# A change to a kernel

A Trainium2 kernel in Tile. Each change is traced through the code before it is run; then its result is given, and at the end why.

## The inputs

From the reference program:

~~~python
kernel_name = 'mk_gnn_resnorm_d1_gnn_r8_718a2d'
~~~

The reference program's inputs, by name, type and shape:

~~~text
x: float32 [6250, 64]
src: int32 [206250]
dst: int32 [206250]
edge_attr_64: float32 [206250, 64]
L0_gnn_Wq: float32 [3, 64, 64]
L0_gnn_bq: float32 [3, 64]
L0_gnn_Wk: float32 [3, 64, 64]
L0_gnn_bk: float32 [3, 64]
L0_gnn_Wv: float32 [3, 64, 64]
L0_gnn_bv: float32 [3, 64]
L0_gnn_We: float32 [3, 64, 64]
L0_gnn_Ws: float32 [3, 64, 64]
L0_gnn_bs: float32 [3, 64]
L0_gnn_ln_gamma: float32 [2, 64]
L0_gnn_ln_beta: float32 [2, 64]
~~~

## The kernel

This version passes the check below. Parts that the changes do not touch are left out, as marked.

~~~python
from contextlib import ExitStack
import concourse.bass as bass
import concourse.tile as tile
from concourse import mybir
from concourse.bass import ds
from concourse.masks import make_identity
from concourse._compat import with_exitstack
F32 = mybir.dt.float32
I32 = mybir.dt.int32
BF16 = mybir.dt.bfloat16
FP16 = mybir.dt.float16
F32R = mybir.dt.float32r
# ... lines 13 to 20 left out
CH = T * P
# ... lines 22 to 25 left out
W = 32
BITS = 5
FAR = 2.0**100
GS = 4
LB = 4
TC = 6
CE = TC * P
HT = TC // 2
HE = HT * P
FB = 4
KB = 4
WB = 8
NW = 8
# ... lines 39 to 41 left out
CELLS = 2 * NW - 1
HALF = NW // 2
GC = 16
ROWS = 8
PICKS = ((8,), (12, 14), (12, 14))
# ... lines 47 to 68 left out
):
    nc = tc.nc
    N = out.shape[0]
    NB = x.shape[0] // P
    NC = dst.shape[0]
    GS = 4
    groups = [(g, min(GS, NB - g)) for g in range(0, NB, GS)]
    J = -(-NC * NB // P)
    const = ctx.enter_context(tc.tile_pool(name="const", bufs=1))
# ... lines 78 to 86 left out
    for i, (w, b) in enumerate(((Wv, bv), (Wk, bk), (Ws, bs))):
        cols = slice(i * D, (i + 1) * D)
        nc.sync.dma_start(wcat[:, :, cols], w.rearrange("l i o -> i l o"))
        nc.scalar.dma_start(bcat[:, :, cols], b.partition_broadcast(P))
# ... lines 91 to 121 left out
    with tc.tile_pool(name="plan", bufs=1) as plan:
        NK = -(-NC // P)
        rows = plan.tile([P, NK, CH], I32, name="rows")
# ... lines 125 to 128 left out
        for k in range(NK):
            n = min(P, NC - k * P)
            nc.sync.dma_start(rows[:n, k, :], dst[k * P : k * P + n, :])
            nc.vector.tensor_reduce(first[:n, k : k + 1], rows[:n, k, :], AX.X, ALU.min)
            nc.vector.tensor_reduce(last[:n, k : k + 1], rows[:n, k, :], AX.X, ALU.max)
# ... lines 134 to 178 left out
        pair = plan.tile([P, J], F32, name="pair")
        nc.gpsimd.iota(pair, pattern=[[1, J]], base=0, channel_multiplier=J, allow_small_or_imprecise_dtypes=True)
# ... lines 181 to 183 left out
        nc.vector.tensor_scalar(of_c, pair, shift[:, 0:1], None, ALU.add)
        for b in range(NB - 1):
            past = plan.tile([P, J], F32, tag="past", bufs=2, name="past")
            nc.vector.tensor_scalar(past, pair, end[:, b : b + 1], None, ALU.is_ge)
# ... lines 188 to 197 left out
    total = nc.values_load(
# ... lines 199 to 201 left out
        skip_runtime_bounds_check_because="a sum of NB counts of at most NC each",
# ... lines 203 to 218 left out
    for layer in range(L):
        table = dram.tile([NB * P, 2 * D], F32, name=f"table{layer}")
        with tc.tile_pool(name=f"node{layer}", bufs=2) as work:
# ... lines 222 to 253 left out
        with tc.tile_pool(name=f"ahead{layer}", bufs=1) as ahead, tc.tile_pool(name=f"edge{layer}", bufs=2) as work:
# ... lines 255 to 276 left out
            def attend(pipe, iv, loaded):
                feat, to, _ = loaded
# ... lines 279 to 294 left out
                p_s = ps("s")
                nc.tensor.matmul(p_s, q, featT, start=True, stop=True)
# ... lines 297 to 299 left out
                nc.vector.tensor_tensor_reduce(
                    out=score,
                    in0=p_s,
# ... lines 303 to 333 left out
        with tc.tile_pool(name=f"post{layer}", bufs=2) as work:
# ... lines 335 to 364 left out
    with tc.tile_pool(name="end", bufs=1) as work:
# ... lines 366 to 403 left out
):
    nc = tc.nc
    N = out.shape[0]
    NB = x.shape[0] // P
    tiles = dst.shape[0] * T
# ... lines 409 to 412 left out
    NK = -(-NC // P)
# ... lines 414 to 419 left out
    for g, n in groups:
        f = min(1.0, (g + n) * P / N)
        slack = 1.0 + 6.0 * (NC * CE * f * (1.0 - f)) ** 0.5 / CE
        done.append(min(NC, int(-(-f * NC // 1) + slack)))
# ... lines 424 to 428 left out
    const = ctx.enter_context(tc.tile_pool(name="const", bufs=1))
# ... lines 430 to 433 left out
    feats = ctx.enter_context(tc.tile_pool(name="feats", bufs=FB))
    tos = ctx.enter_context(tc.tile_pool(name="tos", bufs=2))
    turns = ctx.enter_context(tc.tile_pool(name="turns", bufs=1))
    ahead = ctx.enter_context(tc.tile_pool(name="ahead", bufs=3))
    work = ctx.enter_context(tc.tile_pool(name="work", bufs=2))
    small = ctx.enter_context(tc.tile_pool(name="small", bufs=3))
    gates = ctx.enter_context(tc.tile_pool(name="gates", bufs=4 * LB))
    nodes = ctx.enter_context(tc.tile_pool(name="nodes", bufs=2))
    early = ctx.enter_context(ExitStack())
    sorts = early.enter_context(tc.tile_pool(name="sorts", bufs=2))
    stock = [early.enter_context(tc.tile_pool(name="picks0", bufs=2))]
# ... lines 445 to 451 left out
    def placed(layer, k):
        return k < NT and (layer > 0 or k >= U0)
    def picked(layer, k):
        if not placed(layer, k) or k < LEAD[layer]:
# ... lines 456 to 469 left out
    def fetch(layer, k):
        c0, m = batches[k]
        feat = feats.tile([P, LB * TC * 2 * D], F32, name="feat")
        if layer or placed(layer, k):
            half = feat[:, LB * TC * D :]
            if layer and placed(layer, k):
# ... lines 476 to 481 left out
        if not placed(layer, k):
# ... lines 483 to 491 left out
    def depth(n):
        return [(n // 2 + 1 - pair) // 2 for pair in range(LB // 2)]
# ... lines 494 to 516 left out
        pending.extend((layer, k, c) for c in range(batches[k][1]))
    def release(layer, upto, copy=nc.vector.tensor_copy):
        while pending and pending[0][0] == layer and pending[0][1] * LB + pending[0][2] < upto:
            layer, k, c = pending.pop(0)
# ... lines 521 to 537 left out
    rows = [start[:, k * CE : (k + 1) * CE].bitcast(I32) for k in range(NK)]
    nc.vector.memset(rows[NK - 1], N)
    for k in range(NK):
# ... lines 541 to 543 left out
        nc.sync.dma_start(rows[k][:whole, :], dst[e0 : e0 + whole * CE].rearrange("(c e) -> c e", e=CE))
        if whole < n:
            e0 += whole * CE
            nc.sync.dma_start(
                rows[k][whole:n, : REST * P], dst[e0 : e0 + REST * P].rearrange("(c e) -> c e", e=REST * P)
# ... lines 549 to 585 left out
    def locate(k, m):
        half = HE // 2
        for i in range(4):
            at = slice(k * CE + i * half, k * CE + (i + 1) * half)
            room = nodes.tile([P, 2, GS, P], F32, name="w", bufs=1).rearrange("p h j c -> p (h j c)")
            place = room[:, :half]
            bits = room[:, half : half + (BITS + 1) * half // 2].bitcast(BF16)
# ... lines 593 to 615 left out
        for at in (j * (BITS + 1), P + j * W):
# ... lines 617 to 628 left out
    for k in range(NK):
        n = min(P, NC - k * P)
        nc.vector.tensor_reduce(span[:n, k, 0:1], rows[k][:n, :], AX.X, ALU.min)
        nc.vector.tensor_reduce(span[:n, k, 1:2], rows[k][:n, :], AX.X, ALU.max)
# ... lines 633 to 638 left out
    def mask_out(k):
        n = min(P, NC - k * P)
        nc.vector.tensor_scalar(
            start[:n, k * CE : (k + 1) * CE], rows[k][:n], float(N), span[:n, k, 0:1], ALU.min, ALU.subtract
        )
    eq = const.tile([D, L, P], F32, name="eq")
    be = const.tile([P, L], F32, name="be")
    def widen(i):
# ... lines 647 to 649 left out
        room = nodes.tile([P, GS * P], F32, name="qs", bufs=1)
        e, wqT = room[:D, :P], room[:D, P : P + D]
# ... lines 652 to 668 left out
    def judge():
        for _ in range(3):
# ... lines 671 to 707 left out
    left = const.tile([1, CELLS, 2 * GC], BF16, name="left")
# ... lines 709 to 718 left out
    def tools():
# ... lines 720 to 735 left out
            bound[:, 2:CELLS:2], ruler[:, : NW - 1], float(STEP), float(WB * P), ALU.mult, ALU.add
        )
        nc.vector.memset(left[:, 0], 0.0)
        at = [ident[:, i::W] for i in range(ROW_K + 1)]
        nc.vector.scalar_tensor_tensor(keyc[:, 0], at[ROW_H], float(P), at[ROW_P], ALU.mult, ALU.add)
        whole = small.tile([P, LB], F32, name="whole", bufs=1)
        nc.vector.scalar_tensor_tensor(whole, at[ROW_H], float(KB), at[ROW_K], ALU.mult, ALU.add)
        nc.vector.scalar_tensor_tensor(pickc[:, 0], whole, float(P), at[ROW_P], ALU.mult, ALU.add)
        nc.vector.tensor_copy(pickc[:, 1], at[ROW_K])
        for row in (keyc, pickc[:, 1:]):
            for j in range(2):
                nc.vector.tensor_copy(row[:, 1, j::2], row[:, 0, 1 - j :: 2])
        for stamp in stamps:
            nc.vector.memset(stamp, 0.0)
            nc.vector.memset(stamp[:, :, ROW_ONE], 1.0)
    marks = {}
    def mark(g):
        c0 = g * GC
        m = min(GC, NT * LB - c0)
        n = m * TC
        H = 2 * m
        k, r0 = c0 // P, c0 % P
        S = src_b[:, c0 * TC : c0 * TC + n]
        misc = sorts.tile([P, ROWS, GC * TC], BF16, name="misc")[:, :, :n]
        pos = sorts.tile([P, GC * TC], F32, name="pos")[:, :n]
        room = sorts.tile([P, NW + 2, GC * TC], F32, name="spare", bufs=1)
        spare = room[:, :, :n]
        wide = room[:, :NW].rearrange("p r c -> p (r c)")
        past = wide.bitcast(BF16).rearrange("p (q i h) -> p q i h", q=2 * NW, i=HT)[:, :, :, :H]
        ranks = wide.bitcast(FP16).rearrange("p (i q h) -> p i q h", q=2 * NW, i=HT)[:, :, :, :H]
        kinds = sorts.tile([P, CELLS, HT, 2 * GC], BF16, name="kinds", bufs=1)[:, :, :, :H]
        flags = sorts.tile([P, 4, GC * TC], BF16, name="flags", bufs=1)
        adds = flags.rearrange("p r (i h) -> p r i h", i=HT)[:, :, :, :H]
        sofar = small.tile([1, NW, 2 * GC], F32, name="sofar", bufs=1)[:, :, :H]
        by = "p (h i) -> p h i"
        across = "p (h i) -> p i h"
        r, u, v = spare[:, NW], spare[:, NW + 1], spare[:, 0]
        nc.vector.tensor_tensor(
            past,
            S.rearrange(across, i=HT).unsqueeze(1).to_broadcast([P, CELLS + 1, HT, H]),
            bound.unsqueeze(2).unsqueeze(3).to_broadcast([P, CELLS + 1, HT, H]),
            ALU.is_ge,
        )
        yield
        nc.vector.tensor_tensor(kinds, past[:, :CELLS], past[:, 1:], ALU.subtract)
# ... lines 781 to 786 stand in the diff
        over = left[:, :, :H]
        yield
        for w in range(NW):
            nc.vector.scalar_tensor_tensor(
                sofar[:, w], total[:, 2 * w], -float(QUOTA), over[:, 2 * w], ALU.add, ALU.add
            )
            if w < NW - 1:
                nc.vector.scalar_tensor_tensor(
                    over[:, 2 * w + 2], sofar[:, w], 0.0, total[:, 2 * w + 1], ALU.min, ALU.add
                )
            if w % 3 == 2:
                yield
# ... lines 799 to 811 stand in the diff
        nc.vector.tensor_tensor(ranks[:, :, :4], ranks[:, :, :4], ranks[:, :, 4:NW], ALU.add)
        nc.vector.tensor_tensor(ranks[:, :, :2], ranks[:, :, :2], ranks[:, :, 2:4], ALU.add)
        nc.vector.tensor_tensor(r.rearrange(across, i=HT), ranks[:, :, 0], ranks[:, :, 1], ALU.add)
        yield
        el, back = [flags[:, i, :n] for i in range(2)]
        nc.vector.tensor_scalar(el, r, float(QUOTA), None, ALU.is_lt)
        nc.vector.tensor_scalar(back, r, 0.0, None, ALU.is_lt)
        nc.vector.scalar_tensor_tensor(r, u, float(QUOTA), r, ALU.mult, ALU.add)
        which, turned = spare[:, 2].bitcast(I32), spare[:, 3]
        nc.vector.scalar_tensor_tensor(which, back, -1.0, u, ALU.mult, ALU.add)
        nc.vector.tensor_scalar(which, which, 1, None, ALU.bitwise_and)
        nc.vector.tensor_scalar(turned, which, -2.0 * QUOTA, float(QUOTA), ALU.mult, ALU.add)
        nc.vector.tensor_tensor(turned, turned, odd[:, :n], ALU.mult)
        nc.vector.tensor_tensor(r, r, turned, ALU.add)
        yield
        pa = ps("a")
        taken = pa[:, :n].rearrange(by, i=HT)
        ends_up = el.rearrange(by, i=HT)
# ... lines 830 to 835 stand in the diff
        wide = spare[:, 1]
        nc.scalar.copy(wide, el)
        nc.vector.copy_predicated(pos, wide.bitcast(I32), r)
        yield
        whole = [spare[:, 2 + i].bitcast(I32) for i in range(2)]
        nc.vector.scalar_tensor_tensor(v, u, -float(STEP), S, ALU.mult, ALU.add)
        nc.vector.scalar_tensor_tensor(whole[1], back, float(STEP), v, ALU.mult, ALU.add)
        nc.scalar.copy(whole[0], S)
        nc.vector.copy_predicated(whole[0], wide.bitcast(I32), whole[1])
        nc.vector.tensor_scalar(whole[1], whole[0], P - 1, None, ALU.bitwise_and)
        nc.scalar.copy(misc[:, ROW_P - 1], whole[1])
        yield
        shift_by = P.bit_length() - 1
        other = [u.bitcast(I32), r.bitcast(I32)]
        nc.vector.tensor_scalar(other[0], whole[0], shift_by + KB.bit_length() - 1, None, ALU.logical_shift_right)
        nc.scalar.copy(misc[:, ROW_H - 1], other[0])
        nc.vector.tensor_scalar(other[1], whole[0], shift_by, KB - 1, ALU.logical_shift_right, ALU.bitwise_and)
        nc.scalar.copy(misc[:, ROW_K - 1], other[1])
        yield
        pn = ps("a")
        w0 = r0 // W * W
        wide = min(W, NC - k * P - w0)
        place = pn[:, : TC * wide].rearrange("p (t c) -> p c t", t=TC)[:, r0 - w0 : r0 - w0 + m]
        for t in range(TC):
            nc.tensor.transpose(
                pn[:, t * wide : (t + 1) * wide],
# ... lines 862 to 867 stand in the diff
            nc.vector.tensor_scalar(row, v, 2.0**b, None, ALU.is_ge)
            if b:
                nc.vector.scalar_tensor_tensor(v, row, -(2.0**b), v, ALU.mult, ALU.add)
            if b == 2:
                yield
        marks[g] = misc, pos
        yield
    moved = set()
    crossed = set()
    class Part:
        def __init__(self, move, h, i):
            self.move, self.h, self.i = move, h, i
        def load(self):
            h = self.h
            self.raw = sorts.tile([P, 2, HT * D], F32, name="raw", bufs=5)
            e0 = (self.move.c0 + 2 * self.i) * CE
            mine = ea[e0 : e0 + 2 * CE].rearrange("(c h t p) d -> h p c t d", c=2, h=2, p=P)[h]
            for c in range(2):
                nc.sync.dma_start(self.raw[:, c].rearrange("p (t d) -> p t d", d=D), mine[:, c])
        def prepare(self, stage):
            def upper(whole):
                return whole.bitcast(BF16)[:, :, 1::2]
            if stage == 0:
                self.rest = sorts.tile([P, 2, HT * D], F32, name="rest", bufs=2)
                nc.vector.tensor_tensor(self.rest, self.raw, upper(self.raw), ALU.subtract)
            elif stage == 1:
                end = sorts.tile([P, 2, HT * D], BF16, name="end", bufs=2)
                nc.vector.tensor_tensor(end, self.rest, upper(self.rest), ALU.subtract)
                self.thirds = upper(self.raw), upper(self.rest), end
    class Move:
        def __init__(self, k, n):
            self.k, self.c0 = k, k * LB
            self.eT = [None, None]
            self.stamp = stamps[n % 2]
            self.hits = {}
            self.parts = [Part(self, h, i) for h in range(2) for i in range(2)]
        def impress(self):
            misc, self.pos = marks[self.c0 // GC]
            self.at = (self.c0 % GC) * TC
            spots = slice(self.at, self.at + LB * TC)
            nc.vector.tensor_copy(self.stamp[:, :, :BITS], misc[:, :BITS, spots].rearrange("p r c -> p c r"))
            nc.vector.tensor_copy(
                self.stamp[:, :, ROW_P : ROW_K + 1], misc[:, BITS:, spots].rearrange("p r c -> p c r")
            )
        def row(self, h, i, t):
# ... lines 913 to 917 left out
        def products(self, h, i, t):
            if not t:
                self.px = ps("x")
                if i:
                    self.pm = ps("m")
            for part in range(3):
                for j in range(2):
                    nc.tensor.matmul(
                        self.px[j * D : (j + 1) * D, :HE],
                        self.parts[2 * h + i].thirds[part][:, j, t * D : (t + 1) * D],
                        self.hits[h, 2 * i + j, t],
                        start=(t == 0 and part == 0),
                        stop=(t == HT - 1 and part == 2),
                    )
            if i:
                for c in range(LB):
                    nc.tensor.matmul(
                        self.pm[c * W : (c + 1) * W, :HE],
                        self.stamp[:, c * TC + h * HT + t, :],
                        self.hits.pop((h, c, t)),
                        start=(t == 0),
                        stop=(t == HT - 1),
                    )
            if t == HT - 1:
                self.drain(h, i)
        def drain(self, h, i):
            def halves(t):
# ... lines 945 to 947 left out
            if i:
                if not h:
                    self.to = sorts.tile([P, CE], BF16, name="to", bufs=1)
                nc.scalar.copy(halves(self.to), spread(self.pm))
            if not h:
                self.eT[i] = sorts.tile([P, CE], F32, name="eT")
            nc.scalar.copy(halves(self.eT[i]), spread(self.px))
# ... lines 955 to 957 left out
        def across(self, i, h):
# ... lines 959 to 963 left out
            if placed(0, self.k):
# ... lines 965 to 971 left out
            if not placed(0, self.k):
# ... lines 973 to 978 left out
        def shade(self, h):
# ... lines 980 to 982 left out
            cols = slice(h * HE, (h + 1) * HE)
            nc.tensor.matmul(pm[:, :HE], codeW, self.to[:, cols], start=True, stop=True)
            nc.scalar.copy(self.mask[:, cols], pm[:, :HE])
# ... lines 986 to 1029 left out
    def sorter():
# ... lines 1031 to 1034 left out
        for move in moves:
            g = move.c0 // GC
            if g not in [a for a, _ in marked]:
                marked.append((g, move))
# ... lines 1039 to 1044 left out
        yield from mark(marked.pop(0)[0])
# ... lines 1046 to 1050 left out
        opened.append(True)
        yield
        marking = iter(())
        for n, move in enumerate(moves):
            if marked and (n + 2 >= len(moves) or moves[n + 2] is marked[0][1]):
                marking = mark(marked.pop(0)[0])
            for s in range(n * 4 * HT, (n + 1) * 4 * HT):
                part, t = steps[s]
                if part is move.parts[3] and not t and n + 1 < len(moves):
                    for _ in marking if moves[n + 1].c0 // GC not in marks else ():
# ... lines 1061 to 1067 left out
                move.products(part.h, part.i, t)
# ... lines 1069 to 1084 left out
    held = []
    lacking = []
    def split(w, y):
        at = w % HALF * WB
# ... lines 1089 to 1100 left out
            yield
    SLOTS = NK * CE // (WB * D)
    def reload(layer):
        while held and (len(held) > 1 or not lacking):
            split(*held.pop(0))
        if not lacking:
            return
        w = lacking[0]
        if all((layer - 1, g) in written for g, _ in groups if g * P < w * STEP + WB * P):
            lacking.pop(0)
            y = start[:, w % SLOTS * WB * D :][:, : WB * D].rearrange("p (j d) -> p j d", d=D)
            nc.sync.dma_start(y, range_of(layer, w))
            held.append((w, y))
    class Picker:
        def __init__(self, layer):
            self.layer = layer
            self.room = 4 if layer else 2
            self.plan = {k: depth(picked(layer, k)) for k in range(len(batches)) if picked(layer, k)}
            self.todo = [(k, t) for k in self.plan for t in range(self.plan[k][0])]
            self.free = list(range(self.room))
            self.hots = {}
            self.which = {}
            self.quarter = 0
            self.swaps = []
            self.late = []
            self.ready = set(keys)
        def aim(self):
            while self.free and self.todo and (self.layer, self.todo[0][0]) in self.ready:
                k, t = self.todo.pop(0)
                n = 2 * sum(t < most for most in self.plan[k]) * P
                if k not in self.which:
                    m = NP * LB
                    which = small.tile([P, m, KB], F32, name="which", bufs=2)
                    nc.vector.tensor_tensor(
                        which,
                        kbs[:, k].rearrange("p v c -> p (v c)").unsqueeze(2).to_broadcast([P, m, KB]),
                        four[:, :KB].unsqueeze(1).to_broadcast([P, m, KB]),
                        ALU.is_equal,
                    )
                    self.which[k] = which
                at = self.free.pop(0)
                hot = stock[0].tile([P, NH, LB * P], F32R, name=f"hot{at}", bufs=1)[:, :, :n]
                first = t * LB * P
                for h in range(NH):
                    nc.vector.tensor_scalar(
# ... lines 1146 to 1153 stand in the diff
                nc.scalar.copy(spare, those[:, 0])
                nc.scalar.copy(those[:, 0], those[:, 1])
                nc.scalar.copy(those[:, 1], spare)
# ... lines 1157 to 1163 stand in the diff
            for b in range(1, KB):
                nc.vector.copy_predicated(
                    found,
                    which[:, first : first + 2, b].bitcast(I32).unsqueeze(2).to_broadcast([P, 2, D]),
                    px[:, :, b],
# ... lines 1169 to 1188 stand in the diff
                        those, b0 = parts[w // HALF], w % HALF * WB
                        for h in range(NH):
                            for i in range(2):
                                nc.tensor.matmul(
                                    px[:, v].rearrange("p b d -> p (b d)"),
                                    hot[:, h, (2 * pair + v) * P : (2 * pair + v + 1) * P],
                                    those[:, i, b0 + h * KB : b0 + (h + 1) * KB, :].rearrange("p b d -> p (b d)"),
# ... lines 1196 to 1204 stand in the diff
    def late():
        for g, n in groups + [(NB, 1)]:
            for h in range(2):
                nc.scalar.dma_start(
                    tables[h][g * P : (g + n) * P, :].rearrange("(b p) c -> p b c", p=P),
                    empty.unsqueeze(1).to_broadcast([P, n, R]),
                )
            if g == 0:
                nc.scalar.dma_start(ve[:D], Wv.rearrange("l i o -> i l o"))
                nc.scalar.dma_start(ve[D:P], We.rearrange("l i o -> i l o"))
                nc.scalar.dma_start(bvb, bv.partition_broadcast(P))
                nc.scalar.dma_start(gb[:, :, 0, :], gamma.partition_broadcast(P))
                nc.scalar.dma_start(gb[:, :, 1, :], beta.partition_broadcast(P))
            elif g // GS < L:
                widen(g // GS)
            yield
        for k in range(1, NK):
            mask_out(k)
            yield
        yield from locate(NK - 1, NC - (NK - 1) * P)
    def project(layer, g, n, y):
        pt = ps("a")
        for j in range(n):
            nc.tensor.transpose(pt[:D, j * P : (j + 1) * P], y[:, j, :], ident)
        xT = nodes.tile([D, GS * P], F32, name="xT", bufs=1)
        nc.vector.tensor_copy(xT[:, : n * P], pt[:D, : n * P])
        yield
        pe = ps("a")
        nc.tensor.matmul(pe[:, : n * P], eq[:, layer, :], xT[:, : n * P], start=True, stop=True)
        qs = nodes.tile([P, GS * P], F32, name="qs", bufs=1)
        nc.scalar.activation(qs[:, : n * P], pe[:, : n * P], AF.Identity, bias=be[:, layer : layer + 1])
        if layer:
            yield
        nc.sync.dma_start(qq[:, g * P : (g + n) * P], qs[:, : n * P])
        yield
        pk = ps("g")[:, : n * (D + 1)].rearrange("p (j c) -> p j c", j=n)
        for j in range(n):
            nc.tensor.matmul(pk[:, j, :], xT[:, j * P : (j + 1) * P], ws[:, layer, :], start=True, stop=True)
        skip = nodes.tile([P, GS, D + 1], F32, name="skip", bufs=1)[:, :n]
        nc.vector.tensor_tensor(skip, pk, sb[:, layer : layer + 1, :].to_broadcast([P, n, D + 1]), ALU.add)
        yield
        nc.sync.dma_start(skS[:, g : g + n, :], skip)
    def begin(g, n):
        y = entered.get(g)
        if y is None:
# ... lines 1250 to 1272 left out
    def finish(layer, g, n):
# ... lines 1274 to 1284 left out
        if not at_end and g + 2 * GS > NB:
            for _ in range(3):
# ... lines 1287 to 1376 left out
    class Unit:
        def __init__(self, layer, c, m):
            self.layer, self.c, self.m = layer, c, m
            self.rows = m * W
            self.k = c // LB
            self.tiles = size(self.k)
            self.cols = self.tiles * P
            self.halves = [slice(0, HE), slice(HE, self.cols)]
            self.q = ahead.tile([P, LB * W], F32, name="q")
            self.placed = placed(layer, self.k)
            self.plain = not layer and not self.placed
        def shade(self):
            if self.placed:
                self.mask = tos.tile([P, CE], BF16, name="shade")
                nc.sync.dma_start(self.mask, maskS[self.k])
        def cover(self):
            n = self.m * (BITS + 1)
            self.mask = tos.tile([P, CE], BF16, name="shade")
            to = self.mask
            nc.sync.dma_start(to[:n, :], places[self.c : self.c + self.m].rearrange("c b e -> (c b) e"))
            for cols in self.halves:
                w = cols.stop - cols.start
                pc = ps("a")
                nc.tensor.matmul(pc[: self.rows, :w], codeT[:n, : self.rows], to[:n, cols], start=True, stop=True)
                nc.scalar.copy(self.mask[: self.rows, cols], pc[: self.rows, :w])
        def ask(self):
            self.b = []
            for j in range(self.m):
                b = nc.values_load(
# ... lines 1406 to 1409 left out
                    skip_runtime_bounds_check_because="the least of a chunk's nodes, NB*128 at most",
                )
                self.b.append(b)
# ... lines 1413 to 1415 left out
        def across(self):
            self.featT = []
            if not self.placed:
                self.cover()
            self.more()
        def more(self):
            j = len(self.featT)
            if j == self.m:
                return
            self.featT.append(work.tile([P, CE], F32, name="featT", bufs=6))
            if not self.plain:
                self.turned(j, True)
        def turned(self, j, back):
            kept = eaS[self.c + j, :, : self.cols]
            here = self.featT[j][D:, : self.cols]
            if back:
                nc.sync.dma_start(here, kept)
            else:
                nc.sync.dma_start(kept, here)
        def turn(self, j):
            self.more()
            if self.plain:
                for cols in self.halves:
                    pt = ps("a")
                    w = cols.stop - cols.start
                    for t in range(w // P):
                        rows = self.feat(j)[:, cols.start // P + t].rearrange("p h d -> p (h d)")
                        nc.tensor.transpose(pt[:, t * P : (t + 1) * P], rows, ident)
                    nc.scalar.copy(self.featT[j][:, cols], pt[:, :w])
                return
            pt = ps("a")
            n = self.tiles // 2
            assert 2 * n == self.tiles
            rows = self.feat(j)[:, :, 0].rearrange("p t d -> p (t d)")
            for t in range(n):
                nc.tensor.transpose(pt[:, t * P : (t + 1) * P], rows[:, 2 * t * D : 2 * (t + 1) * D], ident)
            featT = self.featT[j][:D, : self.cols].rearrange("d (i h e) -> d i h e", h=2, e=P)
            for h in range(2):
                nc.scalar.copy(
                    featT[:, :, h, :], pt[h * D : (h + 1) * D, : n * P].rearrange("d (i e) -> d i e", e=P)
                )
        def scores(self, h, bank):
            n, cols = self.rows, self.halves[h]
            w = cols.stop - cols.start
            p_s = ps(bank)
# ... lines 1461 to 1466 stand in the diff
                self.part = work.tile([P, R], F32, name="part", bufs=3)
                self.prob = work.tile([P, CE], F32, name="prob", bufs=1)
                self.top = small.tile([P, 2], F32, name="most")
            nc.vector.tensor_tensor_reduce(
                out=self.prob[:n, cols],
                in0=p_s[:n, :w],
                in1=self.mask[:n, cols],
                scale=1.0,
                scalar=self.top[:n, 0:1] if h else M_INIT,
                op0=ALU.add,
                op1=ALU.max,
                accum_out=self.top[:n, h : h + 1],
            )
            if not h:
                return
            neg = self.part[:n, P : P + 1]
            nc.vector.tensor_scalar(neg, self.top[:n, 1:2], -1.0, -M_INIT, ALU.mult, ALU.min)
            nc.scalar.activation(
                self.prob[:n, : self.cols],
                self.prob[:n, : self.cols],
                AF.Exp,
                bias=neg,
                accum_out=self.part[:n, P + 1 : P + 2],
            )
        def weights(self, h, bank):
            n, cols = self.rows, self.halves[h]
            t0, m = h * HT, (cols.stop - cols.start) // P
            p_t = ps(bank)[:, : m * P].rearrange("p (t n) -> p t n", t=m)
            for t in range(m):
                at = (t0 + t) * P
                nc.tensor.transpose(p_t[:, t, :n], self.prob[:n, at : at + P], ident[:n, :n])
            if not h:
                self.probT = work.tile([P, TC, P], F32, name="probT", bufs=1)
            nc.scalar.copy(self.probT[:, t0 : t0 + m, :n], p_t[:, :, :n])
        def sums(self):
            p_g = ps("g")[:, :P]
            batch = loaded[self.layer, self.k]
            for t in range(self.tiles):
                for j in range(self.m):
                    rows = slice(j * W, (j + 1) * W)
                    nc.tensor.matmul(
                        p_g[rows, :].rearrange("n (h d) -> n h d", h=2),
                        self.probT[:, t, rows],
                        batch[:, j, t],
                        start=(t == 0),
                        stop=(t == self.tiles - 1),
                    )
            nc.scalar.copy(self.part[: self.rows, :P], p_g[: self.rows, :])
# ... lines 1515 to 1529 left out
    for _ in first:
        pass
    for _ in rest:
# ... lines 1533 to 1536 left out
    active.append(begin(*groups[1]))
    active.append(divide())
    active.append(late())
    active.append(judge())
    advance()
    sorting = sorter()
    waiting = [begin(g, n) for g, n in groups[2:]]
    chunks = {}
    NU = len(units)
    def ask(layer, u):
        if u < NU:
            chunks[layer, u] = Unit(layer, *units[u])
            chunks[layer, u].ask()
    rooms = [(0, k) for k in range(2, FB)]
    def serve():
        while rooms:
            layer, k = rooms[0]
            if k < NU:
                if not (layer, k) in loaded:
                    fetch(layer, k)
                if not layer and placed(0, k) and k not in moved:
                    return
                await_turn(layer, k)
            elif layer + 1 < L and k - NU < FB:
                if not layer and k - NU not in crossed:
                    return
                fetch(layer + 1, k - NU)
            rooms.pop(0)
    def room(layer, k):
        rooms.append((layer, k))
        serve()
    def move(n):
        for _ in range(n):
            next(sorting, None)
            serve()
    keys = {}
    def decode(layer, k):
        n = picked(layer, k) if k < NT else 0
        if n and (layer, k) not in keys and (layer or k in moved):
            room = max(PICKS[layer]) * P
            keys[layer, k] = stock[0].tile([P, room], FP16, name="keys")
            nc.sync.dma_start(
                keys[layer, k][:, : n * P],
                keyS[k].rearrange("t c e -> (t c e)")[: n * P].partition_broadcast(P),
            )
    class Line:
        def __init__(self, layer):
            self.layer = layer
            self.todo = list(zip(done, groups))
            self.stored = self.summed = 0
        def sums(self, u):
# ... lines 1588 to 1601 stand in the diff
                self.stored = u + 1
            ended = sum(units[self.stored - 1]) if self.stored else 0
            while self.todo and self.todo[0][0] <= ended:
                ending.append(finish(self.layer, *self.todo.pop(0)[1]))
    def step(n=1):
        for _ in range(n):
            advance()
    current = [0]
    def close_up(n=1):
        step(n)
        for _ in range(n):
            advance(ending)
        if lacking or held:
            reload(current[0] + 1)
    ask(0, 0)
    chunks[0, 0].across()
    chunks[0, 0].shade()
    serve()
    for layer in range(L):
        line = Line(layer)
        assert not picked(layer, 0)
        def free(u, j):
            lead = 2 * LB if not layer else min(2 * LB, LB + u)
            release(layer, u * LB + j + (0 if not layer else 1) + lead, nc.scalar.copy)
        picker = Picker(layer)
        for u in range(NU - 2):
            this = chunks[layer, u]
            picking = picker.batch(u + 1)
            n = picked(layer, u + 1)
            n //= 2
            pace = 0 if layer else 6 if u < 3 else 3
# ... lines 1633 to 1652 stand in the diff
                        line.store()
# ... lines 1654 to 1665 stand in the diff
                    line.weights(u - 1, 1)
# ... lines 1667 to 1672 stand in the diff
                decode(layer, k)
        picker.flush()
        more = layer + 1 < L
        for _ in sorting:
            pass
        serve()
        assert not picker.todo and not picker.hots
        if more:
            current[0] = layer
            lacking.extend(range(NW))
            if not layer:
                early.close()
                stock[0] = ctx.enter_context(tc.tile_pool(name="picks", bufs=2))
                parts.append(stock[0].tile([P, 2, HALF * WB, D], F32R, name="parts", bufs=1))
# ... lines 1687 to 1692 stand in the diff
        line.scores(u - 1, 1, "m")
        ask(layer, u + 1)
        last = chunks[layer, u + 1]
        last.across()
        last.shade()
        close_up()
        full.turn(1)
        free(u, 1)
        line.store()
        line.weights(u - 1, 0)
        close_up()
        full.turn(2)
        free(u, 2)
        line.weights(u - 1, 1, "x")
        full.turn(3)
        free(u, 3)
        free(u, 4)
        assert not pending
        close_up()
# ... lines 1712 to 1717 stand in the diff
        line.weights(u, 0)
        line.weights(u, 1, "x")
        close_up()
# ... lines 1721 to 1732 stand in the diff
            decode(layer + 1, 0)
            decode(layer + 1, 1)
            decode(layer + 1, 2)
            ask(layer + 1, 0)
            chunks[layer + 1, 0].across()
            chunks[layer + 1, 0].shade()
        while active or len(ending) > 1:
            close_up()
        while ending and (not more or (layer, groups[-1][0]) not in written):
            close_up()
        if more:
            assert all((layer, g) in written for g, n in groups)
            for k in range(FB):
                if (layer + 1, k) not in loaded:
                    fetch(layer + 1, k)
                if k:
                    await_turn(layer + 1, k)
                else:
                    gather_all(layer + 1, k)
            while lacking or held:
                reload(layer + 1)
            while ending:
                close_up()
def kernel_body(tc: tile.TileContext, *args):
    nc = tc.nc
    with tc.tile_pool(name="flag", bufs=1) as pool:
        irregular = pool.tile([1, 1], I32, name="irregular")
        with tc.manual_schedule(engines={ENG.PE, ENG.DVE, ENG.Activation, ENG.SP, ENG.Pool}):
            main_path(tc, *args, irregular)
        flag = nc.values_load(irregular[0:1, 0:1], min_val=0, max_val=1, skip_runtime_bounds_check_because="a comparison")
        with tc.If(flag > 0):
            general_path(tc, *args)
_W = ["Wq", "bq", "Wk", "bk", "Wv", "bv", "We", "Ws", "bs", "ln_gamma", "ln_beta"]
def kernel(**inputs):
    import numpy as np
    import concourse.bacc as bacc
    from concourse.bass_utils import run_bass_kernel_spmd
    x, src, dst, ea = (np.asarray(inputs[n]) for n in ("x", "src", "dst", "edge_attr_64"))
    N, E = x.shape[0], src.shape[0]
    NP, NC = -(-N // P) * P, -(-E // CH)
    EP = NC * CH
    arrays = {
        "x": np.concatenate([x, np.zeros((NP - N, D), x.dtype)]),
        "src": np.ascontiguousarray(
            np.concatenate([src, np.zeros(EP - E, src.dtype)]).reshape(NC, T, P).transpose(2, 0, 1).reshape(P, NC * T)
# ... lines 1778 to 1785 left out
    args = [nc.dram_tensor(n, a.shape, mybir.dt.from_np(a.dtype), kind="ExternalInput").ap() for n, a in arrays.items()]
    args.append(nc.dram_tensor("out_0", (N, D), F32, kind="ExternalOutput").ap())
# ... lines 1788 to 1791 left out
~~~

## The check

Each version is built for the chip and then run in the instruction-level simulator with its race detector on. The run must end, and the outputs must be finite and agree with the reference within bounds. A version can fail by a data race, a semaphore race, a deadlock, NaN or inf, wrong values, a read of memory that it has not written, or a refusal by the build. The simulator fills memory that was never written with NaN and refuses most reads of bytes that still belong to an earlier tile. Tile gives a tile its slot at its first write; tiles of one tag take their slots in the order in which the code first writes them, while other ready work may be reordered; a deadlock over slots is found when the kernel is built.

## Change 1, to the kernel above

~~~diff
--- before.py
+++ after.py
@@ -781,6 +781,7 @@
         nc.vector.tensor_tensor(adds, past[:, 1:NW:2], past[:, NW + 1 :: 2], ALU.add)
         nc.vector.tensor_tensor(adds[:, :2], adds[:, :2], adds[:, 2:], ALU.add)
         nc.vector.tensor_tensor(u.rearrange(across, i=HT), adds[:, 0], adds[:, 1], ALU.add)
+        yield
         total = ps("a")[0:1, : CELLS * H].rearrange("o (q h) -> o q h", q=CELLS)
         for j in range(HT):
             nc.tensor.matmul(total, ones[:, 0:1], kinds[:, :, j], start=(j == 0), stop=(j == HT - 1))
@@ -799,13 +800,14 @@
         nc.vector.tensor_scalar(over[:, 1:CELLS:2], sofar[:, : NW - 1], 0.0, None, ALU.min)
         nc.vector.tensor_reduce(few[:, : NW - 1, g], over[:, 2:CELLS:2], AX.X, ALU.min)
         nc.vector.tensor_reduce(few[:, NW - 1 :, g], sofar[:, NW - 1 :], AX.X, ALU.min)
+        yield
         for i in range(HT):
             before = ps("a")[:, : CELLS * H].rearrange("p (q h) -> p q h", q=CELLS)
             nc.tensor.matmul(before, ones[0:1, :], over, start=True, stop=False)
             for j in range(i + 1):
                 nc.tensor.matmul(before, ones if j < i else tri, kinds[:, :, j], start=False, stop=(j == i))
+            yield
             nc.vector.tensor_tensor(ranks[:, i, :CELLS], before, kinds[:, :, i], ALU.mult)
-            yield
         nc.vector.tensor_tensor(
             ranks[:, :, : NW - 1], ranks[:, :, : NW - 1], ranks[:, :, NW:CELLS], ALU.add
         )
@@ -830,6 +832,7 @@
         for i in range(HT):
             for j in range(i + 1):
                 nc.tensor.matmul(taken[:, :, i], ones if j < i else tri, ends_up[:, :, j], start=(j == 0), stop=(j == i))
+        yield
         nc.vector.tensor_tensor(
             pos.rearrange(by, i=HT), spot.unsqueeze(1).to_broadcast([P, H, HT]), taken, ALU.subtract
         )
@@ -862,6 +865,7 @@
                 start[w0 : w0 + wide, k * CE + t * P : k * CE + (t + 1) * P],
                 ident[w0 : w0 + wide, w0 : w0 + wide],
             )
+        yield
         nc.vector.tensor_copy(v.rearrange("p (c t) -> p c t", t=TC), place)
         for b in reversed(range(BITS)):
             row = misc[:, b]
@@ -1146,8 +1150,8 @@
                         hot[:, h], keys[self.layer, k][:, first : first + n], rank[:, h : h + 1], None, ALU.is_equal
                     )
                 self.hots[k, t] = at, hot
-        def swap(self):
-            while self.swaps:
+        def swap(self, left=0):
+            while len(self.swaps) > left:
                 k, pair, n = self.swaps.pop(0)
                 those = loaded[self.layer, k][P // 2 :, 2 * pair : 2 * pair + 2, :n, 0]
                 spare = stock[0].tile([P, n, D], F32, name="swap", bufs=2)[P // 2 :]
@@ -1157,7 +1161,7 @@
         def evacuate(self):
             if not self.late:
                 return
-            k, pair, t, px, which, _ = self.late.pop()
+            k, pair, t, px, which = self.late.pop()
             found = loaded[self.layer, k][:, 2 * pair : 2 * pair + 2, t, 0]
             nc.scalar.copy(found, px[:, :, 0])
             first = t * LB + 2 * pair
@@ -1169,20 +1173,17 @@
                 )
             if t == self.plan[k][pair] - 1:
                 self.swaps.append((k, pair, t + 1))
-        def clear(self, bank):
-            if self.late and self.late[0][-1] == bank:
-                self.evacuate()
         def flush(self):
             self.evacuate()
             self.swap()
         def batch(self, k):
             for pair, most in enumerate(self.plan.get(k, ())):
                 for t in range(most):
-                    self.swap()
-                    self.evacuate()
+                    if not self.layer:
+                        self.swap()
                     self.aim()
                     at, hot = self.hots[k, t]
-                    bank = "x" if self.layer else "pssp"[self.quarter]
+                    bank = "x" if self.layer else "ppsp"[self.quarter]
                     px = ps(bank).rearrange("p (s b d) -> p s b d", s=2, b=KB)
                     for v in range(2):
                         w = t * WT + v
@@ -1196,9 +1197,13 @@
                                     start=(h == 0 and i == 0),
                                     stop=(h == NH - 1 and i == 1),
                                 )
-                    self.late.append((k, pair, t, px, self.which[k], bank))
+                    self.late.append((k, pair, t, px, self.which[k]))
                     if not any(t < more for more in self.plan[k][pair + 1 :]):
                         self.free.append(self.hots.pop((k, t))[0])
+                    if self.layer:
+                        due = len(self.swaps)
+                        self.evacuate()
+                        self.swap(len(self.swaps) - due)
                     self.aim()
                     yield
             self.which.pop(k, None)
@@ -1461,6 +1466,11 @@
             for j in range(self.m):
                 rows = slice(j * W, (j + 1) * W)
                 nc.tensor.matmul(p_s[rows, :w], self.q[:, rows], self.featT[j][:, cols], start=True, stop=True)
+            self.scored = p_s
+        def most(self, h):
+            n, cols = self.rows, self.halves[h]
+            w = cols.stop - cols.start
+            p_s = self.scored
             if h and self.plain and self.k >= NT:
                 self.turned(0, False)
             if not h:
@@ -1588,14 +1598,22 @@
             if u < 0:
                 return
             chunks[self.layer, u].sums()
-            room(self.layer, u + FB)
             self.summed = u + 1
+        def refill(self, u):
+            if u >= 0:
+                room(self.layer, u + FB)
         def weights(self, u, h, bank="p"):
             if u >= 0:
                 chunks[self.layer, u].weights(h, bank)
-        def scores(self, u, h, bank="s"):
+        def products(self, u, h, bank="s"):
             if u >= 0:
                 chunks[self.layer, u].scores(h, bank)
+        def most(self, u, h):
+            if u >= 0:
+                chunks[self.layer, u].most(h)
+        def scores(self, u, h, bank="s"):
+            self.products(u, h, bank)
+            self.most(u, h)
         def store(self):
             for u in range(self.stored, self.summed):
                 chunks[self.layer, u].store()
@@ -1633,20 +1651,21 @@
             while not opened:
                 move(1)
             line.sums(u - 2)
-            picker.clear("s")
-            line.scores(u - 1, 0)
+            line.products(u - 1, 0)
             if waiting:
                 active.append(waiting.pop(0))
             for j in range(LB):
                 picker.quarter = j
                 if j == 2:
-                    picker.clear("p")
                     line.weights(u - 1, 0)
                 this.turn(j)
+                if j == 0:
+                    line.refill(u - 2)
                 free(u, j)
                 if j == 0:
                     if layer:
-                        line.scores(u - 1, 1, "m")
+                        line.most(u - 1, 0)
+                        line.products(u - 1, 1, "m")
                     close_up()
                 else:
                     if j == 1:
@@ -1654,12 +1673,20 @@
                     step()
                 a, b = -(-n * j // LB), -(-n * (j + 1) // LB)
                 move(pace - pace // 2)
+                if not layer and (not j or j == 1 and placed(0, u + 1)):
+                    line.most(u - 1, j)
                 for _ in range(b - a):
                     next(picking, None)
                 move(pace // 2)
+                if not layer:
+                    picker.evacuate()
                 if j == 0:
-                    if not layer:
-                        line.scores(u - 1, 1)
+                    if layer:
+                        line.most(u - 1, 1)
+                    else:
+                        line.products(u - 1, 1)
+                        if not placed(0, u + 1):
+                            line.most(u - 1, 1)
                     ask(layer, u + 1)
                     chunks[layer, u + 1].across()
                 if j == 2:
@@ -1667,6 +1694,8 @@
                     chunks[layer, u + 1].shade()
                     decode(layer, u + 2)
             assert next(picking, None) is None
+            if any(not pair for _, pair, *_ in picker.swaps):
+                picker.flush()
             picker.ready.update(keys)
             picker.aim()
             for k in range(u + 2, u + 4):
@@ -1687,6 +1716,7 @@
         u = NU - 2
         full = chunks[layer, u]
         line.sums(u - 2)
+        line.refill(u - 2)
         line.scores(u - 1, 0)
         full.turn(0)
         free(u, 0)
@@ -1712,6 +1742,7 @@
         line.scores(u, 0)
         line.scores(u, 1, "m")
         line.sums(u - 1)
+        line.refill(u - 1)
         line.store()
         close_up()
         last.turn(0)
@@ -1721,12 +1752,14 @@
         line.scores(u + 1, 0)
         line.scores(u + 1, 1, "m")
         line.sums(u)
+        line.refill(u)
         line.store()
         close_up()
         line.weights(u + 1, 0)
         line.weights(u + 1, 1, "x")
         close_up()
         line.sums(u + 1)
+        line.refill(u + 1)
         line.store()
         close_up()
         if more:
~~~

### Trace

1. Hunks in order.
- `mark`: four added `yield`s and one moved `yield`. They touch PSUM tag "a" (`before`, `taken`, `pn`), the `spare`, `flags` and `kinds` tiles, and `left`.
- Picker: `swap(left)` is partial. `late` loses its bank field and `clear` goes. Layer 0 banks become "ppsp". Layers above 0 evacuate inside `batch`.
- Unit: `scores` is split into the matmuls, with `self.scored`, and `most(h)`.
- Line: `room` moves from `sums` into `refill`; `products` and `most` are added.
- Main loop: new places for the maxima, evacuation and refill, plus a conditional `picker.flush()`.
- Tail: one `refill` after each `sums`.

2. Can the new yields in `mark` strand a slot of tag "a"? `before` is now written by PE, then a yield, then read by `nc.vector.tensor_tensor(ranks[:, i, :CELLS], before, ...)`. During the yield other code writes "a": `turn`, `project`. If no slot were left, PE would stall on a DVE read queued behind DVE work that needs PE. The passing code already keeps `total` across the yield after `over = left[...]` and the yields at w = 2 and w = 5, with its last read at w = 7. That proves a slot of "a" can be held by a mark while other users run. `total` has ended before `before` begins, each `before` is read before the next is made, and `taken` and `pn` are each alone. The mark therefore still holds one slot at a time. The count of "a" slots stands in lines left out.

3. Does a yield let somebody else overwrite the mark's SBUF data? `spare`, `flags` and `kinds` belong to one mark, and only one `marking` is live. `left` is written only by `tools` and the mark. The drain loop `for _ in marking` ignores how many yields there are, and `while not opened: move(1)` waits for the first mark. `marks[g] = misc, pos` still comes last. Closed by those lines.

4. `swap(left)`, layers above 0, with picked = 12. `depth(6*2)` gives (7//2, 6//2) = (3, 3), six picks, matching n = 6. The quarters take 2, 1, 2, 1.
- Pick 3 (pair 0, t = 2): due = 0, evacuation appends a swap, and `swap(1)` leaves it.
- Pick 4: due = 1, nothing is appended, and `swap(0)` performs it.
- Pick 6: pair 1's swap is appended and left.

With picked = 14 the depths are (4, 3), seven picks, and the same pattern follows. Pair 0 is complete before the next iteration's `turn(0)`.

5. Is pair 1's leftover swap done before chunk 2 is transposed by `turn(2)`? In the next iteration the first pick of `batch(u+2)` comes at j = 0: due = 1, then `swap(0)` if nothing is appended. That precedes `turn(2)`. If that next batch had no picks, the swap would be late. The loop runs to u = NU-3, so its last batch is NU-2, followed at once by `picker.flush()` before `full.turn(0)`. In the code before the change the last pick itself stayed in `late` over an empty batch, so its passing already requires picks to continue up to NU-2. NT is left out, but an earlier end would have left the old code's `found` unwritten at `turn(2)`, which contradicts its pass.

6. Layer 0: picked = 8 gives depths (2, 2), one pick per quarter. Each is evacuated by `picker.evacuate()` after `move(pace // 2)`, so `late` never holds two. Pair 0's swap is appended at j = 1 and done at the start of the j = 2 pick. Pair 1's is appended at j = 3 and done at the next j = 0 pick. `which` is carried in the tuple, so `self.which.pop` does not lose it. The last batch is flushed after the loop.

7. Banks in layer 0.
- `products(u-1, 0)` fills "s"; `most(u-1, 0)` reads it at j = 0 before the pick, which uses "p".
- `products(u-1, 1)` refills "s" after that read.
- The j = 1 pick uses "p" and is evacuated before j = 2 `weights` writes "p".
- The j = 2 pick uses "s", after `most(u-1, 1)` at j = 1 or earlier.
- The second `weights` on "p" follows with nothing late.

The order is consistent, so no PE write waits for a reader behind it. The picks' "p" or "s" tile over `move` is no new kind of hold: old "pssp" held both across moves.

8. Is `most(u-1, 1)` called exactly once? It is called at j = 0 when `not placed(0, u + 1)`, otherwise at j = 1 by `j == 1 and placed(0, u + 1)`. The two exclude each other. `self.scored` at each call is the half just produced. With u = 0 all guards see -1 and return.

9. Mask slots: `tos` has 2 buffers. `cover` of unit u+1 writes a mask at j = 0, only when u+1 is not placed, and then `most(u-1, 1)` has already been issued. A placed unit gets its mask by `shade` at j = 2, after j = 1. In layers above 0 `most(u-1, 1)` precedes `across`. No third live mask arises.

10. featT has 6 buffers. When `products(u-1, 1)` is issued, u-1 holds four, and u holds 0 and 1 from `turn(0)`'s `more`. `across` for u+1 comes afterwards. The `self.turned(0, False)` now in `most` reads featT[0], but only for k >= NT, the last unit; the tail's `line.scores(u + 1, 1, "m")` runs its `products` and `most` together. Closed by that, and by `products(u-1, 1)` standing before `across`.

11. prob has one buffer and is first written in `most(u-1, 0)`; `weights(u-2, 1)` was issued at j = 2 of the previous trip. `weights(u-1, 0)` at j = 2 follows the Exp in `most(u-1, 1)`. `part` is made at the same unit order, within its 3 buffers.

12. `refill(u-2)` fetches u+2 into the feat slot of u-2 (FB = 4), whose reader `sums(u-2)` was issued. It stands before `free(u, 0)`, whose bound is u*4 + 1 + 8 in steady later layers, reaching the first chunk of u+2. `pending` is therefore filled in time. In the tail every `sums` has its `refill`, so the cross-layer fetches keep their order.

13. Is a score bank held over something that wants it? In layer 0 "s" is unread during `close_up()` and `move`; in later layers "m" is unread during `close_up()` and the "x" picks. The printed `project` uses "a" and "g", and Part products use "x" and "m" only in layer 0. The banks in `finish`, `begin` and `split` are left out. If one used "s" or "m" there, DVE could wait behind itself and the build would find a deadlock. Nothing printed shows such a use.

14. New operands: `most` reads one tensor from PSUM (`p_s`) and the SBUF mask, as VectorE may (the Trainium skill's PSUM page allows one tensor input from PSUM). `n`, `cols`, `w` and `p_s` are redefined in `most`. No new tile or byte appears.

15. Weighing: no certain fault is found. The riskiest new access is the delayed DVE read of `self.scored`, ordered ahead of each later printed "s" writer by the `most` calls of steps 7 and 8. The remaining doubt is a slot deadlock through an unseen user of "s", "m" or "a". The forecast is a pass.

Verdict before the run: it passes the check (chance of passing: 80 in 100).

### Result

The version passed the check. It also gave the right result on a Trainium2 chip.

## Why change 1 passed

A near version deadlocked:

~~~text
DeadlockException: Deadlock detected!
Tile shade_1631 (needed by I-1632, InstDMACopy from kernel.py::1401) is waiting for a slot of tag 'shade' (without tag= or offset=, a tile's tag is its name) of pool 'tos' (bufs=2); all of that tag's slots are held by shade_507, shade_820.
If the tiles on a line above must be live at the same time, raise bufs= for their tag or give some of them another tag.
  line 1819, in kernel: with tile.TileContext(nc) as tc:
~~~

From that version to this one:

~~~diff
--- before.py
+++ after.py
@@ -1674,5 +1674,5 @@
                 a, b = -(-n * j // LB), -(-n * (j + 1) // LB)
                 move(pace - pace // 2)
-                if not layer and j < 2:
+                if not layer and (not j or j == 1 and placed(0, u + 1)):
                     line.most(u - 1, j)
                 for _ in range(b - a):
@@ -1686,4 +1686,6 @@
                     else:
                         line.products(u - 1, 1)
+                        if not placed(0, u + 1):
+                            line.most(u - 1, 1)
                     ask(layer, u + 1)
                     chunks[layer, u + 1].across()
~~~

The easiest place to break is the mask. `tos` has `bufs=2`, and `cover` of an unplaced unit u+1 writes its `shade` tile inside `chunks[layer, u + 1].across()` at j = 0. Units u-1 and u already hold both slots. The last reader of u-1's mask is the `tensor_tensor_reduce` in `most(u - 1, 1)`, so issuing that call before `across()` lets the slot be released. The lines `if not placed(0, u + 1):` and `line.most(u - 1, 1)` put it there. When u+1 is placed, its mask is first written by `shade()` at j = 2, so `most` may run at j = 1.

The near version ran `most` under `if not layer and j < 2:`, always putting half 1 at j = 1, after `across()`. Its message says `shade_1631` waits while `shade_507` and `shade_820` hold both slots. Likely these are the masks of u+1, u-1 and u; the message does not name the units or the queue that closes the cycle. Likely work queued before the late `most` needs PE or Activation results that stand behind `cover`'s matmul and copy, under `manual_schedule`.

The deciding rule, that a tile of a full tag waits for a slot release, comes from the message together with the order in the code. The layers above 0 call `line.most(u - 1, 1)` before `across()` too.

The trace in hindsight. The forecast was right. Step 9, with step 8, decided it: two `tos` slots, and `most(u - 1, 1)` issued before `cover` whenever u+1 is unplaced. Step 15 named the delayed read of `self.scored` as the riskiest access, while the near version broke on the mask slots. Steps 2 and 13 rested on left-out lines (the slot count of "a", the banks in `finish`, `begin` and `split`); the pass settles that no slot deadlock arises there in this build. Step 5 inferred from the earlier pass that picks continue up to NU-2, since NT and most of `picked` are not printed; it also left the new conditional `picker.flush()` in the loop untraced.

To carry over. When a reader is moved later in a hand-ordered schedule, check for every tile it reads, not only the PSUM bank, that it is still issued before the next first write that needs that tile's slot, separately for each branch that decides when that write occurs.
